# A change to a kernel

A Trainium2 kernel in Tile. Each change is traced through the code before it is run; then its result is given, and at the end why.

## The inputs

From the reference program:

~~~python
kernel_name = 'mk_seq_postln_d1_jaxref_r4_9f0d09'
~~~

The reference program's inputs, by name, type and shape:

~~~text
L0_attn_query: float32 [16, 512, 256]
L0_attn_wq: float32 [256, 256]
L0_attn_wk: float32 [256, 256]
L0_attn_wv: float32 [256, 256]
L0_attn_wo: float32 [256, 256]
L0_attn_Aq: float32 [256, 8]
L0_attn_Bq: float32 [8, 256]
L0_attn_Av: float32 [256, 8]
L0_attn_Bv: float32 [8, 256]
L0_ffn_W_exp: float32 [256, 1024]
L0_ffn_b_exp: float32 [1024]
L0_ffn_up_weights: float32 [10, 512, 2, 2]
L0_ffn_up_bias: float32 [1024]
L0_ffn_down_weights: float32 [10, 512, 2, 2]
L0_ffn_W_con: float32 [1024, 256]
L0_ffn_b_con: float32 [256]
L0_ffn_down_bias: float32 [256]
~~~

## The kernel

This version passes the check below.

~~~python
from collections import deque
from contextlib import ExitStack
import numpy as np
import concourse.bass as bass
import concourse.tile as tile
from concourse import mybir
from concourse.masks import make_identity
from concourse._compat import with_exitstack
F32 = mybir.dt.float32
BF16 = mybir.dt.bfloat16
AF = mybir.ActivationFunctionType
ALU = mybir.AluOpType
PSUM = bass.MemoryType.PSUM
P = 128
NH = 16
DH = 16
HG = 32
NG = P // HG
NS = 10
NSP = 7
LN_EPS = 1e-5
MASKED = -float(2**30)
HUGE = 3.0e38
LORA_SCALE = 32.0 / 8.0
QK_SCALE = 1.0 / DH**0.5
BEHIND = 3
@with_exitstack
def decoder_layer(
    ctx: ExitStack,
    tc: tile.TileContext,
    x: bass.AP,
    xT: bass.AP,
    wq: bass.AP,
    wk: bass.AP,
    wv: bass.AP,
    wo: bass.AP,
    lora_in: bass.AP,
    wexpT: bass.AP,
    coef: bass.AP,
    up_bias: bass.AP,
    wcon: bass.AP,
    biases: bass.AP,
    rope: bass.AP,
    paths: bass.AP,
    out: bass.AP,
):
    nc = tc.nc
    B, T, D = x.shape
    NT = T // P
    NC = D // P
    DHID = wcon.shape[0]
    NHC = DHID // P
    DA = D + 1
    NQ = NC * 2
    const = ctx.enter_context(tc.tile_pool(name="const", bufs=1))
    small = ctx.enter_context(tc.tile_pool(name="small", bufs=2))
    ring2 = ctx.enter_context(tc.tile_pool(name="ring2", bufs=2))
    zpool = ctx.enter_context(tc.tile_pool(name="z", bufs=3))
    ppool = ctx.enter_context(tc.tile_pool(name="probs", bufs=3))
    hpool = ctx.enter_context(tc.tile_pool(name="hid", bufs=1))
    dram = ctx.enter_context(tc.tile_pool(name="dram", bufs=4, space=bass.MemoryType.DRAM))
    ps_w = ctx.enter_context(tc.tile_pool(name="ps_w", bufs=3, space=PSUM))
    ps_a = ctx.enter_context(tc.tile_pool(name="ps_a", bufs=1, space=PSUM))
    ps_b = ctx.enter_context(tc.tile_pool(name="ps_b", bufs=1, space=PSUM))
    ps_pv = ctx.enter_context(tc.tile_pool(name="ps_pv", bufs=1, space=PSUM))
    def bank(name, shape):
        return ps_w.tile(shape, F32, tag="w", name=name)
    wqk = const.tile([P, NC, 2 * D], F32, name="wqk")
    wv_sb = const.tile([P, NC, D], F32, name="wv_sb")
    wo_sb = const.tile([P, NC, D], F32, name="wo_sb")
    rope_sb = const.tile([P, 2, T], F32, name="rope_sb")
    lora = const.tile([8, 4, D], F32, name="lora")
    nc.scalar.dma_start(wqk[:, :, 0:D], wq.rearrange("(c p) e -> p c e", p=P))
    nc.sync.dma_start(lora, lora_in)
    xTs, zs = {}, {}
    def load_xT(b):
        xTs[b] = ring2.tile([P, NC, T], F32, tag="xT", name=f"xT_{b}")
        nc.sync.dma_start(xTs[b], xT[b].rearrange("(c p) t -> p c t", p=P))
    def load_x(b):
        zs[b] = zpool.tile([P, NT, D], F32, tag="z", name=f"z_{b}")
        nc.sync.dma_start(zs[b], x[b].rearrange("(t p) d -> p t d", p=P))
    load_xT(0)
    nc.scalar.dma_start(wqk[:, :, D : 2 * D], wk.rearrange("(c p) e -> p c e", p=P))
    nc.scalar.dma_start(wv_sb, wv.rearrange("(c p) e -> p c e", p=P))
    nc.sync.dma_start(rope_sb, rope)
    early = hpool.tile([P, NHC * T], F32, tag="h", name="early")
    ya = early[:, 0 : NHC * DA].rearrange("p (c d) -> p c d", d=DA)
    nfac = NHC * (2 * P - 2)
    factors = [early[:, NHC * DA : NHC * DA + nfac], None]
    def load_factors(side):
        nc.scalar.dma_start(factors[side], paths[:, side, :])
    coefs = const.tile([P, 2, NS - NSP, NHC, 2], F32, name="coefs")
    ubias = const.tile([P, NHC], F32, name="ubias")
    wdn = const.tile([P, NHC, D], F32, name="wdn")
    bias2 = const.tile([P, 2, D], F32, name="bias2")
    yb = const.tile([P, NHC * DA], F32, name="yb")
    wup = yb[:, 0 : NC * DHID].rearrange("p (c e) -> p c e", c=NC)
    factors[1] = yb[:, 0:nfac]
    def load_more(n):
        if n == 0:
            load_factors(0)
        elif n == 1:
            nc.scalar.dma_start(ya, wexpT.rearrange("(c p) d -> p c d", p=P))
        elif n == 2:
            nc.scalar.dma_start(wdn, wcon.rearrange("(c p) d -> p c d", p=P))
            nc.scalar.dma_start(coefs, coef)
        elif n == 3:
            load_factors(1)
        else:
            nc.scalar.dma_start(ubias, up_bias)
            nc.scalar.dma_start(wo_sb, wo.rearrange("(c p) e -> p c e", p=P))
            nc.scalar.dma_start(bias2, biases.partition_broadcast(P))
    hbias = const.tile([P, NHC], F32, name="hbias")
    causal = const.tile([P, T], F32, name="causal")
    nc.vector.memset(causal, 0.0)
    nc.gpsimd.affine_select(
        out=causal[:, T - P : T],
        in_=causal[:, T - P : T],
        pattern=[[-1, P]],
        compare_op=ALU.is_ge,
        fill=MASKED,
        base=0,
        channel_multiplier=1,
    )
    junk = const.tile([P, T], BF16, name="junk")
    ones_row = const.tile([NG, T], F32, name="ones_row")
    nc.vector.memset(ones_row, 1.0)
    ident = const.tile([P, P], F32, name="ident")
    make_identity(nc, ident)
    power = const.tile([P, NT], F32, name="power")
    nc.gpsimd.memset(power, -0.5)
    lead = const.tile([P, 1], F32, name="lead")
    rest = const.tile([P, 1], F32, name="rest")
    odd = const.tile([P, 1], F32, name="odd")
    for ap, most, some, rows in ((lead, 0.0, 1.0, 1), (rest, 1.0, 0.0, 1), (odd, 1.0, 0.0, DH)):
        nc.gpsimd.memset(ap, most)
        for g in range(NG):
            nc.gpsimd.memset(ap[HG * g : HG * g + rows, :], some)
    warm = const.tile([P, 1], F32, name="warm")
    nc.scalar.activation(warm, power[:, 0:1], AF.Exp)
    for n, w_sb in ((0, wqk), (2, wv_sb)):
        for c in range(NC):
            pl = bank(f"pl_{n}_{c}", [P, D])
            nc.tensor.matmul(
                pl, lora[:, n, c * P : (c + 1) * P], lora[:, n + 1, :], start=True, stop=True
            )
            nc.vector.scalar_tensor_tensor(
                w_sb[:, c, 0:D], pl, LORA_SCALE, w_sb[:, c, 0:D], ALU.mult, ALU.add
            )
    NR = 3
    qz, kz, vaugs, mxs = [], [], [], []
    for r in range(NR):
        qz.append([const.tile([P, 2, T], F32, name=f"qz{r}_{c}") for c in range(NC)])
        kz.append([const.tile([P, 2, T], F32, name=f"kz{r}_{c}") for c in range(NC)])
    for r in range(2):
        vaugs.append(const.tile([P, NT, NH // 2, 2 * HG + 2], F32, name=f"vaug{r}"))
    for c in range(NC):
        mxs.append(const.tile([P, 2, NG, NT], F32, name=f"mx{c}"))
    def slots(ap, first, count):
        return ap.rearrange("(g i) t -> g i t", i=HG)[:, first : first + count, :]
    for r in range(2):
        nc.gpsimd.memset(vaugs[r], 1.0)
    def block(side, r):
        at = NHC * ((2 << r) - 2)
        return factors[side][:, at : at + NHC * (2 << r)]
    def multiply_paths(side, r):
        m = 1 << r
        if side == 0:
            cur = block(side, r).rearrange("p (c two m) -> p c two m", c=NHC, two=2)
            prev = block(side, r - 1).rearrange("p (c o m) -> p c o m", c=NHC, o=1)
            prev = prev.to_broadcast([P, NHC, 2, m])
        else:
            cur = block(side, r).rearrange("p (c m two) -> p c m two", c=NHC, two=2)
            prev = block(side, r - 1).rearrange("p (c m o) -> p c m o", c=NHC, o=1)
            prev = prev.to_broadcast([P, NHC, m, 2])
        nc.vector.tensor_tensor(cur, cur, prev, ALU.mult)
    def within_chunk(side, c, y, cols):
        pb = bank(f"fold_{side}_{c}", [P, cols])
        nc.tensor.matmul(
            pb, block(side, NSP - 1)[:, c * P : (c + 1) * P], y[:, c, :], start=True, stop=True
        )
        nc.scalar.copy(y[:, c, :], pb)
    def across_chunks(side, s, c, y, cols):
        pair = (c, c ^ (1 << (s - NSP)))
        parts = {}
        def begin():
            for one, other in (pair, pair[::-1]):
                t = small.tile([P, cols], F32, tag="cross", name=f"x_{side}_{s}_{one}", bufs=4)
                nc.scalar.activation(
                    t, y[:, other, :], AF.Identity, scale=coefs[:, side, s - NSP, one, 1:2]
                )
                parts[one] = t
        def rest():
            for one in pair:
                nc.vector.scalar_tensor_tensor(
                    y[:, one, :], y[:, one, :], coefs[:, side, s - NSP, one, 0:1], parts[one],
                    ALU.mult, ALU.add,
                )
        return begin, rest
    def across_by_products(side, s, c, y, cols):
        pair = (c, c ^ (1 << (s - NSP)))
        parts = {}
        def begin():
            for one in pair:
                d = small.tile([P, 2, P], F32, tag="diag", name=f"d_{side}_{s}_{one}", bufs=4)
                for i in range(2):
                    nc.scalar.activation(
                        d[:, i, :],
                        ident,
                        AF.Identity,
                        scale=coefs[:, side, s - NSP, one, i : i + 1],
                    )
                parts[one] = d
        def rest():
            for one, other in (pair, pair[::-1]):
                ps = bank(f"pd_{side}_{s}_{one}", [P, cols])
                for i, chunk in enumerate((one, other)):
                    nc.tensor.matmul(
                        ps, parts[one][:, i, :], y[:, chunk, :], start=(i == 0), stop=(i == 1)
                    )
                parts["ps", one] = ps
            for one in pair:
                nc.scalar.copy(y[:, one, :], parts["ps", one])
        return begin, rest
    def all_across(side, y, cols):
        stages = range(NSP, NS) if side == 0 else range(NS - 1, NSP - 1, -1)
        for s in stages:
            for c in range(NHC):
                if not c & (1 << (s - NSP)):
                    by = across_by_products if side == 0 else across_chunks
                    yield by(side, s, c, y, cols)
    def mixed(one, two):
        one, two = list(one), list(two)
        keyed = [((i + 0.5) / len(q), n, t) for n, q in enumerate((one, two)) for i, t in enumerate(q)]
        return [t for _, _, t in sorted(keyed, key=lambda k: k[:2])]
    def up_done(d, half):
        pt = bank(f"ptw_{d}_{half}", [P, 4, P])
        for n in range(4):
            nc.tensor.transpose(pt[:, n, :], ya[:, 4 * half + n, d * P : (d + 1) * P], ident)
        nc.vector.tensor_copy(
            wup[:, d, half * 4 * P : (half + 1) * 4 * P],
            pt.rearrange("p n q -> p (n q)"),
        )
    def idle():
        pass
    def all_within(side, y, cols):
        for r in range(1, NSP):
            yield idle, lambda r=r: multiply_paths(side, r)
        for c in range(NHC):
            yield idle, lambda c=c: within_chunk(side, c, y, cols)
    def fold_tasks():
        def up():
            yield from all_across(0, ya, DA)
            yield idle, lambda: nc.vector.tensor_add(
                hbias, ya[:, :, D : D + 1].rearrange("p c o -> p (c o)"), ubias
            )
            yield idle, lambda: nc.vector.tensor_add(
                bias2[:, 0, :], bias2[:, 0, :], bias2[:, 1, :]
            )
        def down():
            yield from all_across(1, wdn, D)
            yield from all_within(1, wdn, D)
        last = [
            (idle, lambda d=d, half=half: up_done(d, half))
            for d in range(NC)
            for half in range(2)
        ]
        return list(all_within(0, ya, DA)), mixed(down(), up()) + last
    def project(b, side, c):
        pq = bank(f"pqk_{b}_{side}_{c}", [P, T])
        e = side * D + c * P
        for d in range(NC):
            nc.tensor.matmul(
                pq, wqk[:, d, e : e + P], xTs[b][:, d, :], start=(d == 0), stop=(d == NC - 1)
            )
        own = (qz, kz)[side][b % NR][c][:, 0, :]
        if side == 0 and b == 1:
            nc.scalar.mul(own, pq, QK_SCALE)
        elif side == 0:
            nc.vector.tensor_scalar(own, pq, QK_SCALE, None, ALU.mult)
        elif b < 2:
            nc.scalar.copy(own, pq)
        else:
            nc.vector.tensor_copy(own, pq)
        swap = ring2.tile([P, T], F32, tag="swap", name=f"swap_{b}_{side}_{c}", bufs=4)
        for e in range(2):
            nc.sync.dma_start(
                swap.rearrange("(i two) t -> i two t", two=2)[:, e, :],
                own.rearrange("(i two) t -> i two t", two=2)[:, 1 - e, :],
            )
        return swap
    def turn(b, side, c, step):
        swap = state["pr", b, side, c]
        z = (qz, kz)[side][b % NR][c]
        engine = nc.vector if b == 0 and c == 0 else nc.gpsimd
        if step == 0:
            engine.tensor_tensor(z[:, 0, :], z[:, 0, :], rope_sb[:, 0, :], ALU.mult)
            return
        if step == 1:
            engine.tensor_tensor(swap, swap, rope_sb[:, 1, :], ALU.mult)
            return
        engine.tensor_tensor(z[:, 0, :], z[:, 0, :], swap, ALU.add)
    def part(b, side, c, step):
        z = (qz, kz)[side][b % NR][c]
        if step == 1:
            nc.sync.dma_start(
                slots(z[:, 0, :], DH, 1), ones_row.rearrange("g (o t) -> g o t", o=1)
            )
        elif side == 0:
            nc.scalar.activation(z[:, 1, :], z[:, 0, :], AF.Identity, scale=rest)
        else:
            nc.scalar.activation(z[:, 1, :], z[:, 0, :], AF.Identity, scale=odd, bias=lead)
    def project_v(b, t):
        pv = bank(f"pvv_{b}_{t}", [P, D])
        for d in range(NC):
            nc.tensor.matmul(
                pv,
                xTs[b][:, d, t * P : (t + 1) * P],
                wv_sb[:, d, :],
                start=(d == 0),
                stop=(d == NC - 1),
            )
        nc.scalar.copy(
            vaugs[b % 2][:, t, :, 1 : 1 + 2 * HG].rearrange("p g (h i e) -> p g h i e", h=2, e=2)[
                :, :, :, :, 0
            ],
            pv.rearrange("p (g h i) -> p g h i", h=2, i=DH),
        )
    PER_QUAD = 5
    SLOTS = (((0, 0),), ((0, 1),), ((1, 0), (3, 0)), ((1, 1), (3, 1)))
    GROUPS = ((0,), (1, 3), (2,))
    def width(block):
        return T - block * P
    def largest(b, c, par, placed):
        q, k_ = qz[b % NR][c], kz[b % NR][c]
        mms, later = [], []
        for block, pair, ps, at in placed:
            n, t = width(block), NT - 1 - block
            for i in range(2):
                g = 2 * pair + i
                rows = slice(HG * g, HG * g + (HG if par else DH))
                mms.append(
                    lambda i=i, rows=rows, at=at, n=n, t=t, ps=ps: nc.tensor.matmul(
                        ps[:, i, at : at + n],
                        q[rows, par, t * P : n],
                        k_[rows, par, 0:n],
                        start=True,
                        stop=True,
                    )
                )
                later.append(
                    lambda i=i, at=at, n=n, t=t, g=g, ps=ps: nc.vector.tensor_tensor_reduce(
                        out=junk[:, 0:n],
                        in0=ps[:, i, at : at + n],
                        in1=causal[:, T - n : T],
                        scale=-1.0,
                        scalar=HUGE,
                        op0=ALU.add,
                        op1=ALU.min,
                        accum_out=mxs[c][:, par, g, t : t + 1],
                    )
                )
        return mms, lambda: [f() for f in later]
    def place_largest(b, c):
        pt = bank(f"ptm_{b}_{c}", [HG, P])
        nc.tensor.transpose(pt, mxs[c].rearrange("p e g t -> p (e g t)"), ident)
        mT = ring2.tile([HG, P], F32, tag="mT", name=f"mT_{b}_{c}")
        nc.scalar.copy(mT, pt)
        rows = dram.tile([HG, P], F32, tag="rows", name=f"rows_{b}_{c}")
        nc.sync.dma_start(rows, mT)
        of = rows.rearrange("(e g t) q -> e g (t q)", e=2, t=NT)
        q = qz[b % NR][c]
        for par, first in ((0, DH), (1, 0)):
            row = slots(q[:, par, :], first, 1)
            nc.sync.dma_start(row.rearrange("g o t -> g (o t)"), of[par])
    state = {}
    def weights(b, c, par, placed):
        qt, kt = qz[b % NR][c], kz[b % NR][c]
        group = placed[0][0]
        key = ("pT", b, c, par, group)
        if key not in state:
            state[key] = ppool.tile(
                [P, NG, T], F32, tag="pT", name=f"pT_{b}_{c}_{par}_{group}"
            )
        pT = state[key]
        mms = []
        for block, pair, ps, at in placed:
            n = width(block)
            for i in range(2):
                g = 2 * pair + i
                rows = slice(HG * g, HG * g + (HG if par else DH + 1))
                mms.append(
                    lambda i=i, rows=rows, at=at, n=n, k=block, ps=ps: nc.tensor.matmul(
                        ps[:, i, at : at + n],
                        kt[rows, par, k * P : (k + 1) * P],
                        qt[rows, par, k * P : T],
                        start=True,
                        stop=True,
                    )
                )
        def after():
            for pair in range(2):
                mine = [(block, ps, at) for block, r, ps, at in placed if r == pair]
                if not mine:
                    continue
                n = sum(width(block) for block, _, _ in mine)
                ps, at = mine[0][1:]
                heads = slice(2 * pair, 2 * pair + 2)
                nc.scalar.activation(pT[:, heads, 0:n], ps[:, :, at : at + n], AF.Exp)
                at = 0
                for block, _, _ in mine:
                    diag = pT[:, heads, at : at + P]
                    nc.gpsimd.affine_select(
                        out=diag,
                        in_=diag,
                        pattern=[[0, 2], [1, P]],
                        compare_op=ALU.is_ge,
                        fill=0.0,
                        base=0,
                        channel_multiplier=-1,
                    )
                    at += width(block)
        return mms, after
    def weigh(b, c, par, group):
        pT = state.pop(("pT", b, c, par, group))
        if group == 0:
            state["po"] = ps_pv.tile([P, T], F32, tag="pv", name=f"po_{b}_{c}_{par}")
        po = state["po"]
        at = 0
        for k in GROUPS[group]:
            n = width(k)
            for g in range(NG):
                first = 0 if par else HG + 1
                nc.tensor.matmul(
                    po[HG * g : HG * (g + 1), k * P : T],
                    vaugs[b % 2][:, k, NG * c + g, first : first + HG],
                    pT[:, g, at : at + n],
                    start=(k == 0),
                    stop=(group == 2),
                )
            at += n
        if group == 2:
            normalize_heads(b, c, par, po)
    def rows_of(ap, e):
        return ap.rearrange("(i two) t -> i two t", two=2)[:, e, :]
    def normalize_heads(b, c, par, po):
        x = ring2.tile([P, T], F32, tag=f"x{par}", name=f"x_{b}_{c}_{par}", bufs=1 if par else 3)
        nc.scalar.copy(x, po)
        if par == 0:
            sums = ring2.tile([P, T], F32, tag="sums", name=f"sums_{b}_{c}")
            state["heads", b, c] = x, sums
            nc.sync.dma_start(rows_of(sums, 0), rows_of(x, 1))
        else:
            even, sums = state["heads", b, c]
            nc.sync.dma_start(rows_of(sums, 1), rows_of(x, 0))
            nc.sync.dma_start(rows_of(even, 1), rows_of(x, 1))
    def normalize(b, c, t):
        x, sums = state["heads", b, c]
        ts = slice(t * P, (t + 1) * P)
        nc.vector.reciprocal(sums[:, ts], sums[:, ts])
        nc.vector.tensor_tensor(x[:, ts], x[:, ts], sums[:, ts], ALU.mult)
    def project_out(b, t):
        pw = bank(f"pwo_{b}_{t}", [P, D])
        for c in range(NC):
            nc.tensor.matmul(
                pw,
                state["heads", b, c][0][:, t * P : (t + 1) * P],
                wo_sb[:, c, :],
                start=(c == 0),
                stop=(c == NC - 1),
            )
        z = zs[b]
        nc.vector.tensor_add(z[:, t, :], pw, z[:, t, :])
        stats_of(1, b, t)
    def stats_of(which, b, t):
        if t == 0:
            state["stats", which, b] = small.tile(
                [P, NT, 2], F32, tag=f"stats{which}", name=f"stats{which}_{b}"
            )
        bn = small.tile([P, nc.vector.BN_STATS_DIM], F32, tag="bn", name=f"bn{which}_{b}_{t}")
        nc.vector.bn_stats(bn, zs[b][:, t, :])
        nc.vector.bn_aggr(state["stats", which, b][:, t, :], bn)
    def spread(which, b, t0=0, t1=NT):
        stats = state["stats", which, b]
        if t0 == 0:
            state["norm", which, b] = small.tile(
                [P, 3, NT], F32, tag="norm", name=f"norm{which}_{b}"
            )
        norm = state["norm", which, b]
        ts = slice(t0, t1)
        nc.vector.tensor_scalar(norm[:, 0, ts], stats[:, ts, 1], LN_EPS, None, ALU.add)
        nc.gpsimd.tensor_tensor(norm[:, 1, ts], norm[:, 0, ts], power[:, ts], ALU.pow)
    def offset(which, b, t0=0, t1=NT):
        stats, norm = state["stats", which, b], state["norm", which, b]
        ts = slice(t0, t1)
        nc.vector.scalar_tensor_tensor(
            norm[:, 2, ts], stats[:, ts, 0], -1.0, norm[:, 1, ts], ALU.mult, ALU.mult
        )
    def centre(which, b, t0=0, t1=NT):
        norm = state["norm", which, b]
        for t in range(t0, t1):
            nc.scalar.activation(
                zs[b][:, t, :],
                zs[b][:, t, :],
                AF.Identity,
                bias=norm[:, 2, t : t + 1],
                scale=norm[:, 1, t : t + 1],
            )
    def turn_x1(b, c):
        if c == 0:
            state["x1T", b] = ring2.tile([P, NC, T], F32, tag="x1T", name=f"x1T_{b}", bufs=1)
        pt = bank(f"pt1_{b}_{c}", [P, NT, P])
        for t in range(NT):
            nc.tensor.transpose(pt[:, t, :], zs[b][:, t, c * P : (c + 1) * P], ident)
        nc.vector.tensor_copy(
            state["x1T", b][:, c, :], pt.rearrange("p t q -> p (t q)")
        )
        if c == NC - 1:
            nc.gpsimd.tensor_tensor(
                zs[b],
                zs[b],
                bias2[:, 0:1, :].to_broadcast([P, NT, D]),
                ALU.add,
            )
    def hidden(b, hc, fused=False):
        if hc == 0:
            state["h", b] = hpool.tile([P, NHC, T], F32, tag="h", name=f"h_{b}")
        ph = bank(f"ph_{b}_{hc}", [P, T])
        for c in range(NC):
            nc.tensor.matmul(
                ph,
                wup[:, c, hc * P : (hc + 1) * P],
                state["x1T", b][:, c, :],
                start=(c == 0),
                stop=(c == NC - 1),
            )
        h = state["h", b][:, hc, :]
        if fused:
            nc.scalar.activation(h, ph, AF.Gelu, bias=hbias[:, hc : hc + 1])
        elif hc % 4 == 0:
            nc.vector.tensor_copy(h, ph)
        else:
            nc.scalar.copy(h, ph)
    def gelus(b, count=NHC):
        h = state["h", b]
        for hc in range(count):
            nc.scalar.activation(
                h[:, hc, :], h[:, hc, :], AF.Gelu, bias=hbias[:, hc : hc + 1]
            )
    def contract(b, t, half):
        if half == 0:
            state["py"] = bank(f"py_{b}_{t}", [P, D])
        py = state["py"]
        for hc in range(half * NHC // 2, (half + 1) * NHC // 2):
            nc.tensor.matmul(
                py,
                state["h", b][:, hc, t * P : (t + 1) * P],
                wdn[:, hc, :],
                start=(hc == 0),
                stop=(hc == NHC - 1),
            )
        if half == 1:
            nc.vector.tensor_add(zs[b][:, t, :], py, zs[b][:, t, :])
            stats_of(2, b, t)
    def store(b):
        nc.sync.dma_start(out[b].rearrange("(t p) d -> p t d", p=P), zs[b])
    def finish_tile(b, t):
        spread(2, b, t, t + 1)
        offset(2, b, t, t + 1)
        centre(2, b, t, t + 1)
        nc.sync.dma_start(out[b, t * P : (t + 1) * P, :], zs[b][:, t, :])
    per = PER_QUAD * NQ
    behind = PER_QUAD * BEHIND
    end = B * per + behind
    last = end + 8
    head = 2
    others = {s: [] for s in range(-head, last)}
    holes = {}
    chains = [(c, side) for c in range(NC) for side in range(2)]
    def add(s, f, *args):
        others[s].append(lambda: f(*args))
    def start_projection(b, side, c):
        state["pr", b, side, c] = project(b, side, c)
    for c, side in chains:
        start_projection(0, side, c)
    for c, side in chains:
        for step in range(3):
            add(0 if c and side == 0 else c - head, turn, 0, side, c, step)
    for c, side in chains:
        for step in range(1 + side):
            add(5 if step else 4 if c else -head, part, 0, side, c, step)
    for t in range(NT):
        add((-2, -1, 0, 0)[t], project_v, 0, t)
    for n, at in enumerate((-1, 4, 6, 9, 12)):
        add(at, load_more, n)
    for b in range(B):
        s = b * per
        if b > 0:
            at = {1: (-16, -11, -13, -9), B - 1: (-1, 10, 10, 14)}.get(b, (-3, -1, 4, 14))
            for t in range(NT):
                add(s + at[t], project_v, b, t)
        if b + 1 < B:
            add(s - head * (b == 0), load_xT, b + 1)
            at = {0: (2, 5, 7, 10), 1: (3, 6, 8, 11)}.get(b, (10, 10, 10, 10))
            for i, (c, side) in enumerate(chains):
                holes.setdefault(s + at[i], []).append(
                    lambda b=b, side=side, c=c: start_projection(b + 1, side, c)
                )
                turning = s + max(at[0] + 1 + 3 * i, at[i] + 1)
                for step in range(3):
                    add(turning + step, turn, b + 1, side, c, step)
                for step in range(1 + side):
                    add(turning + (6 if i == 3 else 4) + step, part, b + 1, side, c, step)
        add(s + 9, load_x, b)
        add(s + 11, place_largest, b, 0)
        add(s + 21, place_largest, b, 1)
        for c in range(NC if b + 1 < B else 1):
            for t in range(NT):
                at = (27, 28, 29, 31) if c == 0 else (36, 37, 39, 40)
                add(s + (at[t] if b + 1 < B else 29 + t), normalize, b, c, t)
        if b + 1 < B:
            for t in range(NT):
                add(s + 41 + t // 2, project_out, b, t)
            add(s + 42, spread, 1, b)
            add(s + 43, offset, 1, b)
            add(s + 44, centre, 1, b)
            for c in range(NC):
                add(s + 45 + (b + 2 == B), turn_x1, b, c)
        if b + 2 < B:
            for hc in range(NHC):
                add(s + 46 + hc // 2, hidden, b, hc)
            holes.setdefault(s + 50, []).insert(0, lambda b=b: gelus(b))
            for t in range(NT):
                for half in range(2):
                    at = (11, 12, 13, 15, 16, 18, 20, 23)[2 * t + half]
                    if b + 3 == B and t == NT - 1:
                        at = (23, 25)[half]
                    add(s + 40 + at, contract, b, t, half)
            add(s + 63 + 2 * (b + 3 == B), spread, 2, b)
            add(s + 66, offset, 2, b)
            add(s + 68, centre, 2, b)
            add(s + 68, store, b)
    y, z = B - 2, B - 1
    edge = B * per
    for hc, at in enumerate((7, 8, 9)):
        add(edge + at, hidden, y, hc)
    add(edge + 10, gelus, y, 3)
    for hc, at in ((3, 10), (4, 10), (5, 10), (6, 11), (7, 11)):
        add(edge + at, hidden, y, hc, True)
    add(end - 3, contract, y, 0, 0)
    add(end - 1, contract, y, 0, 1)
    add(end + 2, contract, y, 1, 0)
    add(end + 2, contract, y, 1, 1)
    for t in range(NT):
        add(end + 2, normalize, z, NC - 1, t)
    add(end + 2, contract, y, 2, 0)
    for t in range(NT + 1):
        if t < NT:
            add(end + 3, project_out, z, t)
            add(end + 3, spread, 1, z, t, t + 1)
        if t > 0:
            add(end + 3, offset, 1, z, t - 1, t)
            add(end + 3, centre, 1, z, t - 1, t)
    add(end + 3, contract, y, 2, 1)
    add(end + 3, contract, y, 3, 0)
    for c in range(NC):
        add(end + 5, turn_x1, z, c)
    add(end + 5, contract, y, 3, 1)
    for hc in range(NHC):
        add(end + 5, hidden, z, hc, True)
    add(end + 5, spread, 2, y)
    add(end + 6, offset, 2, y)
    add(end + 6, centre, 2, y)
    add(end + 6, store, y)
    for t in range(NT):
        for half in range(2):
            add(end + 7, contract, z, t, half)
        add(end + 7, finish_tile, z, t)
    first, second = fold_tasks()
    fold = first + second
    tasks_at = dict(zip(range(2, behind), (0, 1, 2, 3, 4, 4, 5, 5, 5, 6, 9, 11, 14)))
    for s in range(behind, 2 * per + 5):
        tasks_at[s] = len(first) + -(-len(second) * (s - behind + 1) // (2 * per + 5 - behind))
    ahead = 0
    given = 0
    due = deque()
    def quad_of(s):
        n, u = divmod(s, PER_QUAD)
        return (n // NQ, n % NQ // 2, n % 2), u
    def place(blocks, ps, at=0):
        placed = []
        for block, pair in blocks:
            placed.append((block, pair, ps, at))
            at += width(block)
        return placed
    for s in range(-head, last):
        m, e = s, s - behind
        kinds = [
            (fn, *quad_of(n))
            for fn, n in ((weights, e), (largest, m))
            if 0 <= n < B * per
        ]
        parts = []
        step = 2
        if kinds and not (len(kinds) == 1 and kinds[0][2] % 2):
            u = kinds[0][2]
            pair0 = ps_b.tile([P, 2, T], F32, tag="b", name=f"pb_{s}")
            pair1 = ps_a.tile([P, 2, T], F32, tag="a", name=f"pa_{s}")
            if len(kinds) == 1:
                fn, quad, u = kinds[0]
                for r, ps in enumerate((pair0, pair1)):
                    parts.append(fn(*quad, place([(k, r) for k in GROUPS[u // 2]], ps)))
            elif u == PER_QUAD - 1:
                step = 4
                for i, (fn, quad, _) in enumerate(kinds):
                    parts.append(
                        fn(*quad, [(2, r, ps, i * 2 * P) for r, ps in enumerate((pair0, pair1))])
                    )
            else:
                for i, (fn, quad, _) in enumerate(kinds):
                    blocks = [(k, (r + i) % 2) for k, r in SLOTS[u]]
                    parts.append(fn(*quad, place(blocks, (pair0, pair1)[i])))
            if kinds[0][0] is weights and (u % 2 if len(kinds) == 2 and u < 4 else True):
                due.append((s, (*kinds[0][1], u // 2)))
        for i in range(0, max([len(p[0]) for p in parts], default=0), step):
            for p in parts:
                for f in p[0][i : i + step]:
                    f()
        for p in parts:
            p[1]()
        while due and due[0][0] < (s if m < B * per else s - 1):
            weigh(*due.popleft()[1])
        for f in others[s]:
            f()
        for f in holes.get(s, ()):
            f()
        to = 0 if s < 2 else tasks_at.get(s, len(fold))
        while given < min(to, len(fold)):
            while ahead < min(given + 3, len(fold)):
                fold[ahead][0]()
                ahead += 1
            fold[given][1]()
            given += 1
def butterfly_coefficients(w, transposed):
    n = 2 * w.shape[1]
    laid = []
    for s in range(NSP, w.shape[0]):
        bit, pair = pairs_of(n, s)
        other = w[s, pair, 1 - bit, bit] if transposed else w[s, pair, bit, 1 - bit]
        laid.append(np.stack([w[s, pair, bit, bit], other], axis=-1))
    laid = np.stack(laid).reshape(-1, n // P, P, 2)
    return np.ascontiguousarray(laid.transpose(2, 0, 1, 3))
def pairs_of(n, s):
    unit = np.arange(n)
    stride = 1 << s
    return (unit >> s) & 1, (unit // (2 * stride)) * stride + unit % stride
def path_coefficients(w, transposed):
    n = 2 * w.shape[1]
    laid = []
    for r in range(NSP):
        s = NSP - 1 - r if transposed else r
        k = np.arange(P)[:, None, None]
        c = np.arange(n // P)[None, :, None]
        m = np.arange(2 << r)[None, None, :]
        if transposed:
            unit = (k & ((2 << s) - 1)) | ((m >> 1) << (s + 1))
            into = m & 1
        else:
            unit = (k >> s << s) | (m & ((1 << s) - 1))
            into = m >> s
        bit, pair = pairs_of(n, s)
        at = c * P + unit
        here = (k >> s) & 1 | 0 * at
        into = into | 0 * at
        laid.append((w[s, pair[at], here, into] if transposed else w[s, pair[at], into, here]))
    return np.concatenate([a.reshape(P, -1) for a in laid], axis=1)
def rope_table(length):
    i = np.arange(0, DH, 2, dtype=np.float32) / np.float32(DH)
    theta = np.arange(length, dtype=np.float32)[:, None] / np.float32(10000.0) ** i[None, :]
    cos, sin = np.cos(theta), np.sin(theta)
    table = np.stack([np.stack([cos, cos], -1), np.stack([-sin, sin], -1)], axis=1)
    table = table.reshape(length, 2, DH).astype(np.float32).transpose(2, 1, 0)
    return np.tile(table, (P // DH, 1, 1))
def kernel(**inputs):
    import concourse.bacc as bacc
    from concourse.bass_utils import run_bass_kernel_spmd
    given = {k: np.asarray(v) for k, v in inputs.items()}
    attn = {k[len("L0_attn_") :]: v for k, v in given.items() if k.startswith("L0_attn_")}
    ffn = {k[len("L0_ffn_") :]: v for k, v in given.items() if k.startswith("L0_ffn_")}
    x = attn["query"]
    by_pair = np.arange(x.shape[-1]).reshape(-1, 2, DH)[:, ::-1].reshape(-1)
    by_dim = np.arange(x.shape[-1]).reshape(-1, 2, DH).transpose(0, 2, 1).reshape(-1)
    feeds = {
        "x": x,
        "xT": x.transpose(0, 2, 1),
        "wq": attn["wq"],
        "wk": attn["wk"],
        "wv": attn["wv"][:, by_pair],
        "wo": attn["wo"][by_dim],
        "lora": np.stack([attn["Aq"].T, attn["Bq"], attn["Av"].T, attn["Bv"][:, by_pair]], axis=1),
        "wexpT": np.concatenate([ffn["W_exp"].T, ffn["b_exp"][:, None]], axis=1),
        "coef": np.stack(
            [
                butterfly_coefficients(ffn["up_weights"], False),
                butterfly_coefficients(ffn["down_weights"], True),
            ],
            axis=1,
        ),
        "up_bias": ffn["up_bias"].reshape(-1, P).T,
        "wcon": ffn["W_con"],
        "biases": np.stack([ffn["b_con"], ffn["down_bias"]]),
        "rope": rope_table(x.shape[1]),
        "paths": np.stack(
            [path_coefficients(ffn["up_weights"], False), path_coefficients(ffn["down_weights"], True)],
            axis=1,
        ),
    }
    nc = bacc.Bacc("TRN2", target_bir_lowering=False, num_devices=1)
    arrays, args = {}, []
    for name, a in feeds.items():
        a = np.ascontiguousarray(a)
        arrays[f"in_{name}"] = a
        args.append(
            nc.dram_tensor(
                f"in_{name}", a.shape, mybir.dt.from_np(a.dtype), kind="ExternalInput"
            ).ap()
        )
    out = nc.dram_tensor("out_y", x.shape, F32, kind="ExternalOutput").ap()
    E = mybir.EngineType
    with tile.TileContext(nc) as tc, tc.manual_schedule(
        engines={E.PE, E.DVE, E.Activation, E.Pool, E.SP}
    ):
        decoder_layer(tc, *args, out)
    r = run_bass_kernel_spmd(nc, [arrays], core_ids=[0])
    return r.results[0]["out_y"]
~~~

## The check

Each version is built for the chip and then run in the instruction-level simulator with its race detector on. The run must end, and the outputs must be finite and agree with the reference within bounds. A version can fail by a data race, a semaphore race, a deadlock, NaN or inf, wrong values, a read of memory that it has not written, or a refusal by the build. The simulator fills memory that was never written with NaN and refuses most reads of bytes that still belong to an earlier tile. Tile gives a tile its slot at its first write; tiles of one tag take their slots in the order in which the code first writes them, while other ready work may be reordered; a deadlock over slots is found when the kernel is built. The race detector takes semaphore waits and drains, with what follows from them, as order. Queue order serves between TensorE's matmuls and transposes, except in the row-tile case below; on another engine it does not order a compute instruction's write after an earlier compute instruction's read, whatever the distance. It also counts as data races, when nothing orders them, two engines on one PSUM bank and 32-partition quadrant, reads included; two matmuls from different row tiles of one tiling mode into one bank and quadrant; and two Pool instructions in which different Q7 cores both read or both write the same 16 partitions, the cores being counted from each operand's start partition. A wait on an engine's compute instruction covers its earlier compute instructions. Most reads of SBUF or PSUM bytes last written under another tensor's name are refused, padding included.

## Change 1, to the kernel above

~~~diff
--- before.py
+++ after.py
@@ -360,7 +360,8 @@
                         accum_out=mxs[c][:, par, g, t : t + 1],
                     )
                 )
-        return mms, lambda: [f() for f in later]
+        pairs = [later[i : i + 2] for i in range(0, len(later), 2)]
+        return mms, [lambda both=both: [f() for f in both] for both in pairs]
     def place_largest(b, c):
         pt = bank(f"ptm_{b}_{c}", [HG, P])
         nc.tensor.transpose(pt, mxs[c].rearrange("p e g t -> p (e g t)"), ident)
@@ -398,29 +399,27 @@
                         stop=True,
                     )
                 )
-        def after():
-            for pair in range(2):
-                mine = [(block, ps, at) for block, r, ps, at in placed if r == pair]
-                if not mine:
-                    continue
-                n = sum(width(block) for block, _, _ in mine)
-                ps, at = mine[0][1:]
-                heads = slice(2 * pair, 2 * pair + 2)
-                nc.scalar.activation(pT[:, heads, 0:n], ps[:, :, at : at + n], AF.Exp)
-                at = 0
-                for block, _, _ in mine:
-                    diag = pT[:, heads, at : at + P]
-                    nc.gpsimd.affine_select(
-                        out=diag,
-                        in_=diag,
-                        pattern=[[0, 2], [1, P]],
-                        compare_op=ALU.is_ge,
-                        fill=0.0,
-                        base=0,
-                        channel_multiplier=-1,
-                    )
-                    at += width(block)
-        return mms, after
+        def after(pair):
+            mine = [(block, ps, at) for block, r, ps, at in placed if r == pair]
+            n = sum(width(block) for block, _, _ in mine)
+            ps, at = mine[0][1:]
+            heads = slice(2 * pair, 2 * pair + 2)
+            nc.scalar.activation(pT[:, heads, 0:n], ps[:, :, at : at + n], AF.Exp)
+            at = 0
+            for block, _, _ in mine:
+                diag = pT[:, heads, at : at + P]
+                nc.gpsimd.affine_select(
+                    out=diag,
+                    in_=diag,
+                    pattern=[[0, 2], [1, P]],
+                    compare_op=ALU.is_ge,
+                    fill=0.0,
+                    base=0,
+                    channel_multiplier=-1,
+                )
+                at += width(block)
+        pairs = sorted({pair for _, pair, _, _ in placed})
+        return mms, [lambda pair=pair: after(pair) for pair in pairs]
     def weigh(b, c, par, group):
         pT = state.pop(("pT", b, c, par, group))
         if group == 0:
@@ -701,7 +700,6 @@
             if 0 <= n < B * per
         ]
         parts = []
-        step = 2
         if kinds and not (len(kinds) == 1 and kinds[0][2] % 2):
             u = kinds[0][2]
             pair0 = ps_b.tile([P, 2, T], F32, tag="b", name=f"pb_{s}")
@@ -711,23 +709,24 @@
                 for r, ps in enumerate((pair0, pair1)):
                     parts.append(fn(*quad, place([(k, r) for k in GROUPS[u // 2]], ps)))
             elif u == PER_QUAD - 1:
-                step = 4
+                blocks = [(2, r, ps) for r, ps in enumerate((pair0, pair1))]
                 for i, (fn, quad, _) in enumerate(kinds):
-                    parts.append(
-                        fn(*quad, [(2, r, ps, i * 2 * P) for r, ps in enumerate((pair0, pair1))])
-                    )
+                    parts.append(fn(*quad, [(*block, i * 2 * P) for block in blocks]))
+                    blocks.reverse()
             else:
                 for i, (fn, quad, _) in enumerate(kinds):
                     blocks = [(k, (r + i) % 2) for k, r in SLOTS[u]]
                     parts.append(fn(*quad, place(blocks, (pair0, pair1)[i])))
             if kinds[0][0] is weights and (u % 2 if len(kinds) == 2 and u < 4 else True):
                 due.append((s, (*kinds[0][1], u // 2)))
-        for i in range(0, max([len(p[0]) for p in parts], default=0), step):
+        for i in range(0, max([len(p[0]) for p in parts], default=0), 2):
             for p in parts:
-                for f in p[0][i : i + step]:
+                for f in p[0][i : i + 2]:
                     f()
-        for p in parts:
-            p[1]()
+        for i in range(max([len(p[1]) for p in parts], default=0)):
+            for p in parts:
+                for f in p[1][i : i + 1]:
+                    f()
         while due and due[0][0] < (s if m < B * per else s - 1):
             weigh(*due.popleft()[1])
         for f in others[s]:
~~~

### Trace

1. The hunks, in order.
- Hunk 1, `largest`: returns a list of closures, each running two entries of `later` (VectorE reads of `ps`, writes to `junk` and `mxs[c]`).
- Hunk 2, `weights`: `after` takes `pair`; one closure per value in `sorted({pair ...})`. Touches `pT` (tag "pT", bufs 3) and `ps`.
- Hunk 3: `step = 2` is removed.
- Hunk 4, branch `u == PER_QUAD - 1`: `blocks` is built once and reversed after each kind. Matmuls now always go two per part per round, and the after-closures are interleaved by index. Touches `pair0` (`ps_b`, tag "b") and `pair1` (`ps_a`, tag "a").

2. Shapes. `ones_row`, `mT` of `[HG, P]` and `mxs` of `2*NG*NT` columns give 8·NT = 32, so NT = 4 and T = 512. `NH // 2 = 8` with index `NG * c + g` gives NC = 2, NQ = 4, per = 20, behind = 15. A tile `[P, 2, T]` fp32 is 4096 bytes per partition, two banks: index `i` selects the bank. No tile is added or resized. `width` is 512, 384, 256, 128 for blocks 0 to 3.

3. Does hunk 1 drop or misbind an entry? `later` gets two entries per element of `placed` (`for i in range(2)`), so its length is 2 or 4 and the slices hold all of them. `both=both` binds each slice. Each inner closure already binds `i, at, n, t, g, ps`.

4. Does hunk 2 lose the empty guard? `pairs` comes from `placed` itself, so `mine[0]` always exists, and `pair=pair` binds the value. In `after`, `ps, at = mine[0][1:]` is a local assignment as before. Lookup is by `r == pair`, so the order of `placed` cannot swap heads.

5. Single-kind steps. s = 0: `largest` only, u = 0, two parts with `placed = [(0, r, ps, 0)]`, two matmuls and one closure each. The order is part 0, then part 1, as before. s = 2: `GROUPS[1] = (1, 3)`, each part has four matmuls and two closures. The new order is block 1 of `pair0`, block 1 of `pair1`, block 3 of `pair0`, block 3 of `pair1`. All are VectorE instructions after all matmuls, with distinct `accum_out` columns (g, t). s = 4 has u = 4 but meets `len(kinds) == 1` first, where `step` was 2 already. In the tail (`weights` only) each part holds one pair, hence one closure: unchanged.

6. Two-kind steps, u = 0..3. For m = 15, e = 0 both have u = 0, since `behind` is a multiple of 5. `weights` has one pair, one closure, in `pair0`. `largest` is in `pair1` with one closure (u = 0, 1) or two (u = 2, 3). Emission: `after`, first `largest` closure, second `largest` closure. That is the old sequence exactly.

7. Two-kind steps, u = 4; first at s = 19 (e = 4, m = 19), then every 5 steps, last at s = B·20 − 1. For i = 0 (`weights`): `placed = [(2,0,pair0,0), (2,1,pair1,0)]`, a fresh list built by the comprehension before `blocks.reverse()`. For i = 1 (`largest`): `[(2,1,pair1,256), (2,0,pair0,256)]`. Pair 0 stays with `pair0` and pair 1 with `pair1`. Columns are 0:256 and 256:512, inside T. For `largest`, t = 4−1−2 = 1, `q[rows, par, 128:256]` gives 128 outputs, `k_[rows, par, 0:256]` the 256 columns. Values and destinations are the old ones.

8. Matmul order at u = 4, with bank and row start (`HG * g`):
- old: W g0 (b.0, row 0), W g1 (b.1, 32), W g2 (a.0, 64), W g3 (a.1, 96), L g0 (b.0, 0), L g1 (b.1, 32), L g2 (a.0, 64), L g3 (a.1, 96).
- new: W g0 (b.0, 0), W g1 (b.1, 32), L g2 (a.0, 64), L g3 (a.1, 96), W g2 (a.0, 64), W g3 (a.1, 96), L g0 (b.0, 0), L g1 (b.1, 32).

Do two row tiles meet in one bank? The Trainium skill, "PSUM — Partial Sum Buffer", says different row tiles may not write one bank at once. Bank a.0 gets g = 2 from both kinds, a.1 g = 3, b.0 g = 0, b.1 g = 1. Rows are `HG*g` plus 16, 17 or 32, all inside one 32-row tile. With `m − e = 15`, three quads apart, `par` differs between the kinds, yet the start partition is the same and K ≤ 32 in both. Each bank sees one row tile within the step; the same page says matmuls complete in program order.

9. Do the `start=True` flags interfere? In a.0 the order is now L (256:512) then W (0:256). By that page a first-flag matmul clears the bits of the bank, not the data. Every matmul here is `start=True, stop=True` and overwrites its own columns; nothing accumulates afterwards. L's data survives W's clear, symmetric to the case in b.0.

10. Row tiles across steps. `pair0` and `pair1` have bufs = 1. At u = 3, `weights` (i = 0) writes pair 1 (rows 64, 96) into `pair0`; at u = 4 `pair0` takes rows 0, 32. The new tile gets the slot only after the earlier tile's readers finish, and those readers wait on the earlier matmuls. First writes per tag stay one tile per step in step order, so no slot cycle appears: the release of step s−1's tiles depends on its Exp and reduces, all emitted before step s.

11. Readers at u = 4. Round 0: `after(0)` (ScalarE Exp reads `pair0[:, :, 0:256]`), then VectorE reduces on `pair1[:, i, 256:512]`. Round 1: `after(1)` (ScalarE reads `pair1[:, :, 0:256]`), then VectorE on `pair0[:, i, 256:512]`. Both engines read the same banks of one tile. Do they collide? The code has no hand-written semaphores, and Tile's bank tracker serializes same-bank accesses of two engines within a tensor, reads included. The edges follow emission order: on `pair0` ScalarE(0) precedes VectorE round 1; on `pair1` VectorE round 0 precedes ScalarE(1). All eight matmuls are emitted before any reader, so each reader also follows the other kind's write to its bank.

12. Do the new edges form a cycle? ScalarE queue: Exp(0), Exp(1). VectorE queue: g2, g3, g0, g1. Exp(1) waits on g2, g3; g0, g1 wait on Exp(0). Exp(0) waits on matmuls and on a "pT" slot; g2, g3 wait on matmuls but on neither Exp of this step. Every edge points to an earlier-emitted instruction. The `pT` tile for group 2 is first written by Exp(0) at the same place relative to `weigh` calls, which still come after the after-loop, so slot demand is unchanged.

13. Same-engine neighbours. The reduces write `junk[:, 0:256]` one after another, tracked as writes to one tile; `mxs[c][:, par, g, 1]` for g = 2, 3, 0, 1 are all written in the step, so `place_largest` finds them. Pool runs `affine_select` on `pT[:, 0:2, 0:128]` then `pT[:, 2:4, 0:128]`, both from partition 0, so each core keeps its own 16 partitions; each follows its Exp through `pT`. No removed line carried a wait.

14. Weighing. The change only reorders at u = 4 and in the early u = 2 steps; destinations, shapes and values are kept. The riskiest new access is the ScalarE Exp on `pair1` now following VectorE reduces in the same banks, ordered by Tile's same-bank tracking within the tile; the row-tile risk is closed by `blocks = [(2, r, ps) for r, ps in enumerate((pair0, pair1))]`, which ties each pair to its tile through the reversal. The forecast is a pass, with a PSUM race the residual risk.

Verdict before the run: it passes the check (chance of passing: 90 in 100).

### Result

The version passed the check.

## Why change 1 passed

A near version failed with a data race:

~~~text
PsumBankConflict: PSUM bank conflict (core 0): PE WRITE(pb_19_583) and the earlier PE WRITE(pb_19_583) both use PSUM bank 5, partitions 0-31, and nothing orders them: the earlier instruction is PE instruction #130 and engine PE is only synchronized with PE instructions through #129. PSUM collision: two Tensor Engine matmuls from different row tiles (stationary operands at SBUF partitions 0 and 64, tiling mode 32x128) write the same PSUM bank quadrant (partitions 0-127 and 0-127) without ordering. The PE array runs different row tiles of one tiling mode concurrently; on trn2 this is NRT error 1004 (PSUM_COLLISION) at 4 or more fp32 columns per matmul and silently wrong sums at 1-2 columns.
[cut]
~~~

From that version to this one (the hunks that bear on the fault; 4 others are left out):

~~~diff
--- before.py
+++ after.py
@@ -328,5 +328,5 @@
         )
     PER_QUAD = 5
-    SLOTS = (((0, 0),), ((0, 1),), ((1, 0), (3, 0)), ((1, 1), (3, 1)), ((2, 0), (2, 1)))
+    SLOTS = (((0, 0),), ((0, 1),), ((1, 0), (3, 0)), ((1, 1), (3, 1)))
     GROUPS = ((0,), (1, 3), (2,))
     def width(block):
@@ -720,4 +709,9 @@
                 for r, ps in enumerate((pair0, pair1)):
                     parts.append(fn(*quad, place([(k, r) for k in GROUPS[u // 2]], ps)))
+            elif u == PER_QUAD - 1:
+                blocks = [(2, r, ps) for r, ps in enumerate((pair0, pair1))]
+                for i, (fn, quad, _) in enumerate(kinds):
+                    parts.append(fn(*quad, [(*block, i * 2 * P) for block in blocks]))
+                    blocks.reverse()
             else:
                 for i, (fn, quad, _) in enumerate(kinds):
~~~

The rule comes from the Trainium skill, "PSUM — Partial Sum Buffer", and the message agrees: matmuls from different row tiles of one tiling mode may not write one bank and quadrant unordered. The row tile is set by `rows = slice(HG * g, ...)` with `g = 2 * pair + i`, the bank by `ps[:, i, ...]`.

In the near version `SLOTS` had a fifth entry, `((2, 0), (2, 1))`, which `place` lays into one tile. At s = 19 (u = 4, the message's `pb_19`) `weights` put pair 0 at columns 0:256 and pair 1 at 256:512 of `pair0`. Bank i = 0 took g = 0 and g = 2: partitions 0 and 64, as the message prints.

The changed branch avoids this through `blocks = [(2, r, ps) for r, ps in enumerate((pair0, pair1))]`. Each tuple holds a pair with its tile, so `blocks.reverse()` alters order only. The two kinds share a bank at columns `i * 2 * P`, with the same g and start partition. The starting kernel had this binding too.

The other entries of `SLOTS` stand in both versions; each holds one pair value, so `(r + i) % 2` gives one row tile per bank. The ScalarE and VectorE reads sharing banks at u = 4 drew no race in the simulator; the chip is not run.

The trace in hindsight. Step 8 decided it: the table of bank and row start shows one g per bank at u = 4, the property that the near version broke. Step 2 inferred NT = 4, T = 512 and NC = 2 from the code; `pb_19` with a conflict at u = 4 fits behind = 15. Step 11 rested on Tile serializing two engines on one bank of a tile, and steps 10 and 12 on slot release and edge order; the pass settles these for the simulator. Step 14 ranked the cross-engine reads as riskiest, while the near version's run shows the row-tile risk.

To carry over. When a change reorders or repacks matmuls with 32-row stationary operands into shared PSUM tiles, tabulate bank against stationary start partition for every step of the schedule. Each bank and quadrant must see one row tile of a tiling mode unless a wait or an explicit drain lies between the writes.
